# A change to a kernel

A Trainium2 kernel in raw Bass. Each change is traced through the code before it is run; then its result is given, and at the end why.

## The inputs

From the reference program:

~~~python
kernel_name = 'mk_xattn_ffn_d4_seqx_r8_7e9906'
~~~

The reference program's inputs, by name, type and shape:

~~~text
x: float32 [8, 128, 256]
ctx_2048: float32 [8, 128, 256]
L0_xattn_ln_w: float32 [256]
L0_xattn_ln_b: float32 [256]
L0_xattn_wq: float32 [2048, 256]
L0_xattn_wq_scale: float32 []
L0_xattn_q_in_scale: float32 [256]
L0_xattn_wqx: float32 [2048, 256]
L0_xattn_wqx_scale: float32 []
L0_xattn_qx_in_scale: float32 [256]
L0_xattn_wk: float32 [1024, 256]
L0_xattn_wk_scale: float32 []
L0_xattn_k_in_scale: float32 [256]
L0_xattn_wv: float32 [1024, 256]
L0_xattn_wv_scale: float32 []
L0_xattn_v_in_scale: float32 [256]
L0_xattn_w_kv_x: float32 [2048, 256]
L0_xattn_qln_w: float32 [128]
L0_xattn_qln_b: float32 [128]
L0_xattn_kln_w: float32 [128]
L0_xattn_kln_b: float32 [128]
L0_xattn_qxln_w: float32 [128]
L0_xattn_qxln_b: float32 [128]
L0_xattn_kxln_w: float32 [128]
L0_xattn_kxln_b: float32 [128]
L0_xattn_wproj: float32 [256, 4096]
L0_xattn_proj_w_scale: float32 []
L0_xattn_proj_in_scale: float32 []
L0_xattn_proj_smooth: float32 [4096]
L0_ffn_gate_weight: float32 [32, 256]
L0_ffn_gate_up_proj: float32 [32, 192, 256]
L0_ffn_down_proj: float32 [32, 256, 96]
L0_ffn_layer_alpha: float32 []
L1_xattn_q_w: float32 [256, 2048]
L1_xattn_q_b: float32 [2048]
L1_xattn_k_w: float32 [256, 2048]
L1_xattn_k_b: float32 [2048]
L1_xattn_v_w: float32 [256, 2048]
L1_xattn_v_b: float32 [2048]
L1_xattn_ki_w: float32 [256, 2048]
L1_xattn_ki_b: float32 [2048]
L1_xattn_vi_w: float32 [256, 2048]
L1_xattn_vi_b: float32 [2048]
L1_xattn_o_w: float32 [2048, 256]
L1_xattn_o_b: float32 [256]
L1_xattn_nq_s: float32 [2048]
L1_xattn_nkt_s: float32 [2048]
L1_xattn_nki_s: float32 [2048]
L1_ffn_Wr: float32 [256, 8]
L1_ffn_br: float32 [8]
L1_ffn_Wd: float32 [8, 256, 16]
L1_ffn_bd: float32 [8, 16]
L1_ffn_Wu: float32 [8, 16, 256]
L1_ffn_bu: float32 [8, 256]
L2_xattn_Wh: float32 [2, 128, 128]
L2_xattn_wg_w: float32 [256, 256]
L2_xattn_wo_w: float32 [256, 256]
L2_xattn_gn_gamma: float32 [256]
L2_xattn_gn_beta: float32 [256]
L2_ffn_w1: float32 [1024, 256]
L2_ffn_w2: float32 [256, 1024]
L3_xattn_Wq: float32 [256, 2048]
L3_xattn_Wk: float32 [256, 512]
L3_xattn_Wv: float32 [256, 512]
L3_xattn_Wo: float32 [2048, 256]
L3_xattn_q_norm_w: float32 [128]
L3_xattn_k_norm_w: float32 [128]
L3_ffn_gate_w: float32 [8, 256]
L3_ffn_w1: float32 [8, 256, 176]
L3_ffn_w2: float32 [8, 176, 256]
L3_ffn_w3: float32 [8, 256, 176]
L3_ffn_sw1: float32 [256, 176]
L3_ffn_sw2: float32 [176, 256]
L3_ffn_sw3: float32 [256, 176]
~~~

## The kernel

This version passes the check below. Parts that the changes do not touch are left out, as marked.

~~~python
from contextlib import ExitStack, contextmanager
import concourse.bass as bass
import numpy as np
from concourse import mybir
from concourse.alu_op_type import AluOpType as ALU
F32 = mybir.dt.float32
F32R = mybir.dt.float32r
BF16 = mybir.dt.bfloat16
U16 = mybir.dt.uint16
ACT = mybir.ActivationFunctionType
X = mybir.AxisListType.X
P = 128
TILES = 8
D = 256
KC = D // P
BANK = 512
HU = BANK // P
# ... lines 18 to 22 left out
EARLY, FIRST_UP = 2, 3
# ... lines 24 to 32 left out
    def sem(self, name):
        return self.nc.alloc_semaphore(name=name)
# ... lines 35 to 62 left out
    at, start = {}, 0
    for name, n in list(VECTORS.items()) + [(s, 1) for s in SCALARS]:
        at[name] = (start, n)
# ... lines 66 to 101 left out
def token_moments(v, res, src, tiles):
    v.drain()
    for i, t in enumerate(tiles):
        v.bn_stats(res.stats[:, i, :], tile_of(src, t))
    v.drain()
    for i, t in enumerate(tiles):
        v.bn_aggr(res.moments[:, t, :], res.stats[:, i, :])
    v.drain()
def march(vts, steps, work):
    last = max(s for _, due in work for s in due)
    for g in range(vts * steps + last):
        for function, due in work:
            for k, s in enumerate(due):
                b, left = divmod(g - s, steps)
# ... lines 116 to 118 left out
    def __init__(self, mem, name, per_tile, before=0):
        self.sem = mem.sem(name)
        self.per_tile, self.before = per_tile, before
    def at(self, b, count):
        return b * self.per_tile + count - self.before
    def wait(self, eng, value):
        if value > 0:
            eng.wait_ge(self.sem, value)
def layer0_attention(nc, top, res, w, before):
    PASSES, VTS = 2, 2 * TILES
    UNITS = [("k", 0), ("q", 0), ("k", 1), ("q", 1), ("v", 0), ("q", 2), ("v", 1), ("q", 3)]
    STEPS = len(UNITS)
    NORMED = [i for i, unit in enumerate(UNITS) if unit[0] != "v"]
    PLAIN = [i for i, unit in enumerate(UNITS) if unit[0] == "v"]
    QUERY = [i for i, unit in enumerate(UNITS) if unit[0] == "q"]
# ... lines 134 to 137 left out
    with phase_memory(nc, "l0a") as mem:
# ... lines 139 to 279 left out
        def _(pe):
# ... lines 281 to 289 left out
            def project(b, i):
# ... lines 291 to 293 left out
                if G >= 3:
                    pb, pi = divmod(G - 3, STEPS)
# ... lines 296 to 310 left out
                else:
# ... lines 312 to 314 left out
                    for c in range(KC):
                        for n, part in enumerate(parts):
# ... lines 317 to 350 left out
            def project_out(b, a):
# ... lines 352 to 355 left out
                for h in range(HU):
                    for n, part in enumerate(wp):
# ... lines 358 to 371 left out
            def first_up(k):
# ... lines 373 to 379 left out
                n, up = divmod(k, 2)
# ... lines 381 to 390 left out
        def _(v):
# ... lines 392 to 401 left out
            for i, (scale, weight) in enumerate((("qx", "wqx"), ("q", "wq"), ("k", "wk"), ("v", "wv"))):
# ... lines 403 to 405 left out
            for p, name in enumerate(("qxln", "qln")):
                for i, part in enumerate("wb"):
# ... lines 408 to 445 left out
            def low(n):
                kind, u, core = chunk_kind(n)
                v.wait_ge(w_high, n + 1)
                cols = slice(u * BANK, (u + 1) * BANK)
# ... lines 450 to 468 left out
            def quantise(b, i):
                b += 1
                core, t = divmod(b, TILES)
# ... lines 472 to 475 left out
                part = slice(i * D, (i + 1) * D)
# ... lines 477 to 498 left out
            def round_mixed(b, a):
                mixed.wait(v, mixed.at(b, a + 1))
                mixed_taken.wait(v, mixed_taken.at(b, a))
                first = a * HU if b >= TILES else 16 + a * HU
                v.tensor_tensor(y16[:].rearrange("p (h n) -> p h n", h=HU), heads(mix_bank),
                                along(inv_smooth[:, first:first + HU], P), ALU.mult).then_inc(mixed_read.sem, 1)
                split(y16[:], m16[:], BANK, lambda: cat_done.wait(v, cat_done.at(b, a))).then_inc(cat_split.sem, 1)
            def add_to_x(b, _):
                projected_out.wait(v, projected_out.at(b, NA))
                xt = res.x[:, b % TILES, :]
                v.scalar_tensor_tensor(xt, out_bank[:, 0:D], out_scale[:, 0:1], xt, ALU.mult, ALU.add)\
# ... lines 510 to 545 left out
        def _(act):
# ... lines 547 to 557 left out
            def high(n):
                kind, u, core = chunk_kind(n)
                cols = slice(u * BANK, (u + 1) * BANK)
# ... lines 561 to 572 left out
            def out_high(p, a):
# ... lines 574 to 576 left out
                rows_of = slice(a * HU, (a + 1) * HU)
                act.activation(wp[0][:, rows_of, :], raw_p[:, rows_of, :], ACT.Copy).then_inc(p_high, 1)
# ... lines 579 to 647 left out
        def _(g):
# ... lines 649 to 658 left out
            def quantise(b, i):
# ... lines 660 to 665 left out
                part = slice(i * D, (i + 1) * D)
# ... lines 667 to 678 left out
            def out_low(p, a):
                g.wait_ge(p_high, p * NA + a + 1)
                rows_of = slice(a * HU, (a + 1) * HU)
                g.tensor_tensor(wp[1][:, rows_of, :], raw_p[:, rows_of, :], wp[0][:, rows_of, :].bitcast(F32),
# ... lines 683 to 695 left out
class Gate:
    def __init__(self, mem, res, name, n, weights, norm, bank):
        self.res, self.n, self.weights, self.norm, self.bank = res, n, weights, norm, bank
# ... lines 699 to 718 left out
    def softmax(self, v, bias=None):
        v.wait_ge(self.logits_made, 1)
        logits = self.view()
        if bias is not None:
# ... lines 723 to 733 left out
    def share(self, v, values, out, floor=None):
        v.tensor_reduce(self.row[0][:], values, X, ALU.add)
        v.drain()
        if floor is not None:
# ... lines 738 to 755 left out
    def top_two(self, v):
        first, second, rest, scratch = (w[:] for w in self.work)
        self.first_largest(v, self.probs[:], first, scratch)
        v.scalar_tensor_tensor(rest, first, -2.0, self.probs[:], ALU.mult, ALU.add)
        v.drain()
        self.first_largest(v, rest, second, scratch)
        v.tensor_tensor(first, first, second, ALU.add)
        v.drain()
        v.tensor_tensor(scratch, first, self.probs[:], ALU.mult)
        v.drain()
        return scratch
def layer0_experts(nc, top, res, w, bias, before):
    E, NCH, INTER = 32, 24, 96
    HALVES, HALF = 2, 4 * P
    NF = HALVES * NCH
    LAG = 10
    DEEP = LAG + 1
# ... lines 773 to 780 left out
    NEXT_ROWS, NEXT = [NCH + LAG + 3, NCH + LAG + 4], [NCH + LAG + 5, NCH + LAG + 6]
# ... lines 782 to 787 left out
    with phase_memory(nc, "l0f") as mem:
# ... lines 789 to 794 left out
        product = mem.sb("product", [DEEP, HALF])
        hidden = mem.sb("hidden", [2, HALF])
# ... lines 797 to 821 left out
        hidden_done = Steady(mem, "l0f_hidden_done", 1)
# ... lines 823 to 829 left out
        gate_banks, up_banks, late_bank, down_banks = res.banks[0:2], res.banks[2:4], res.banks[5], res.banks[6:8]
        w_gate, w_up, w_down, w_route = (res.place["l0_" + k] for k in ("e_gate", "e_up", "e_down", "route"))
        block = mem.ctx.enter_context(nc.Block())
        @block.sync
        def _(sp):
            wide = E * 96 // PIECES
            for i in range(PIECES):
                cols = slice(i * wide, (i + 1) * wide)
# ... lines 838 to 840 left out
        def _(pe):
# ... lines 842 to 878 left out
            def up_products(n, _):
                h, j = divmod(n, NCH)
# ... lines 881 to 885 left out
                for bank, weights in ((gate_banks[n % 2], w_gate), (up_banks[n % 2], w_up)):
                    if weights is w_up and n < FIRST_UP:
                        weights = res.first_up
                    elif weights is w_up and h == 0 and (j == FIRST_UP or j % (NCH // PIECES) == 0):
                        pe.wait_ge(up_loaded[j // (NCH // PIECES)], 16)
# ... lines 891 to 894 left out
            def down_products(n, _):
                h, j = divmod(n, NCH)
                hidden_done.wait(pe, hidden_done.at(n, 1))
# ... lines 898 to 901 left out
                for t in range(4):
                    mm = pe.matmul(down_banks[t // 2][:, (t % 2) * D:(t % 2 + 1) * D], hidden[:, n % 2, t * P:(t + 1) * P],
                                   w_down[:, j, :], start=(j == 0 and t % 2 == 0), stop=(j == NCH - 1),
                                   skip_group_check=True)
                mm.then_inc(down_made.sem, 1)
            march(NF, 1, [(once(LOGITS, gate_logits), [0]), (up_products, [0]), (once(TURN_WEIGHTS, turn_weights), [0]),
                          (once(PAIRS, turn_later), [0]), (down_products, [LAG + 1]),
                          (once(NEXT, turn_next), [0])])
            product_done.wait(pe, product_done.at(NF - 1, 1))
# ... lines 911 to 915 left out
        def _(act):
# ... lines 917 to 940 left out
            def spread_weights(n, _):
                h, j = divmod(n, NCH)
                if j == 0:
                    act.wait_ge(weights_out, 16 * (h + 1))
                hidden_done.wait(act, hidden_done.at(n - RING, 1))
                row = j * P
                while row < (j + 1) * P:
                    e = row // INTER
                    rows_of = min((e + 1) * INTER, (j + 1) * P) - row
                    act.dma_start(spread[row - j * P:row - j * P + rows_of, n % RING, :],
                                  res.l0_weights[e:e + 1, h * HALF:(h + 1) * HALF].broadcast_to([rows_of, HALF]))\
                       .then_inc(spread_in[n % RING], 16)
                    row += rows_of
# ... lines 954 to 959 left out
            march(NF, 1, [(silu_of, [0]), (once(KEPT, keep_logits), [0]), (once(SHIFT, exponentials), [0]),
# ... lines 961 to 963 left out
        def _(v):
            def token_rows(tiles):
                for t in tiles:
# ... lines 967 to 971 left out
            def normalise(values, out, floor=None):
                v.tensor_reduce(row[0][:], values, X, ALU.add)
                v.drain()
                if floor is not None:
# ... lines 976 to 1046 left out
            def multiply(n, _):
                silu_done.wait(v, silu_done.at(n, 1))
                hidden_done.wait(v, hidden_done.at(n - DEEP, 1))
                v.tensor_tensor(product[:, n % DEEP, :], silu[:, n % 2, :], up_banks[n % 2][:], ALU.mult)\
                 .then_inc(product_done.sem, 1)
            def weigh(n, _):
                v.wait_ge(spread_in[n % RING], 32 * (n // RING + 1))
                down_made.wait(v, down_made.at(n - 2, 1))
                v.tensor_tensor(hidden[:, n % 2, :], product[:, n % DEEP, :], spread[:, n % RING, :], ALU.mult)\
                 .then_inc(hidden_done.sem, 1)
            def add_to_x(h):
                down_made.wait(v, down_made.at((h + 1) * NCH - 1, 1))
                for k in range(2):
                    xt = res.x[:, 4 * h + 2 * k:4 * h + 2 * k + 2, :].rearrange("p a n -> p (a n)")
                    v.tensor_tensor(xt, xt, down_banks[k][:], ALU.add).then_inc(x_done, 1)
# ... lines 1062 to 1072 left out
            march(NF, 1, [(weigh, [LAG]), (multiply, [0]), (once(SHIFT, shift_logits), [0]),
# ... lines 1074 to 1076 left out
                          (once(SPLIT, finish_weights), [0]), (once([NCH - 1, NF - 1], add_to_x), [LAG + 1]),
# ... lines 1078 to 1102 left out
def layer1_attention(nc, top, res, w, bias, before):
    EPS, PAIR = 1e-6, 2 * P
    PAIRS, GROUPS, NU, NA, HALF = TILES // 2, 4, 8, 8, 4 * P
    PERIODS = PAIRS + 1
    STEPS = 24
# ... lines 1108 to 1117 left out
    ring_units = sorted([(s, 1, ("k", u)) for u, s in enumerate(KEYS)] + [(s, 1, ("q", u)) for u, s in enumerate(QUERIES)]
                        + [(s, 1, ("v", u)) for u, s in enumerate(VALUES)]
# ... lines 1120 to 1125 left out
    last_units = [unit for _, unit in sorted([(s, ("k3", t)) for t, s in enumerate(L3_KEYS)]
                                             + [(s, ("v3", t)) for t, s in enumerate(L3_VALUES)]
                                             + [(s, ("t3", t)) for t, s in enumerate(L3_TURNED)]
                                             + [(s, ("k2", n)) for n, s in enumerate(L2_KEYS)])]
    with phase_memory(nc, "l1a") as mem:
# ... lines 1131 to 1257 left out
        def _(pe):
            def project(kind, p, u):
# ... lines 1260 to 1269 left out
                elif kind == "v":
                    g, tt = divmod(u, 2)
# ... lines 1272 to 1341 left out
            def project_l2_keys(p, n):
                if p < PAIRS:
                    return
                h, half = divmod(n, 2)
# ... lines 1346 to 1350 left out
            def score(period, j):
                p, (g, tt) = period - 1, divmod(j, 2)
# ... lines 1353 to 1372 left out
            def mix(period, j):
                p, (g, tt) = period - 1, divmod(j, 2)
# ... lines 1375 to 1383 left out
            def project_out(period, j):
                p, (g, tt) = period - 1, divmod(j, 2)
# ... lines 1386 to 1392 left out
                for h in range(HU):
                    mm = pe.matmul(out_bank[:, tt * D:(tt + 1) * D], mixed_t[:, j % 2, h * P:(h + 1) * P],
                                   weights["o"][:, g * HU + h, :], start=(j == 0 and h == 0),
                                   stop=(g == GROUPS - 1 and h == HU - 1), skip_group_check=True)
# ... lines 1397 to 1404 left out
        def _(v):
# ... lines 1406 to 1433 left out
            def keep_values(p, u):
                if p == PAIRS:
                    return
                g, tt = divmod(u, 2)
# ... lines 1438 to 1512 left out
            def add_to_x(period, _):
# ... lines 1514 to 1517 left out
                xt = res.x[:, 2 * p:2 * p + 2, :]
                v.tensor_tensor(xt, xt, bias.rows["o"].unsqueeze(1).broadcast_to([P, 2, D]), ALU.add)
                v.drain()
                v.tensor_tensor(xt, xt, out_bank[:].rearrange("p (a n) -> p a n", a=2), ALU.add).then_inc(x_done.sem, 1)
# ... lines 1522 to 1543 left out
        def _(act):
# ... lines 1545 to 1603 left out
            def keep_l2_keys(p, n):
                if p == PAIRS:
                    h, half = divmod(n, 2)
# ... lines 1607 to 1637 left out
            def query_rstd(p, _):
                if p < PAIRS:
                    q_var_ready.wait(g, q_var_ready.at(p, 1))
                    g.tensor_tensor(q_rstd[:], q_var[:], res.minus_half[:, 0:2], ALU.pow).then_inc(q_rstd_ready.sem, 1)
            def l3_key_rstd(p, t):
                if p == PAIRS:
                    l3_var_ready.wait(g, t + 1)
                    l3_rows_normed.wait(g, t - 1)
                    g.tensor_tensor(l3_rstd[:, t % 2, :], l3_var[:, t % 2, :], res.minus_half[:, 0:HU], ALU.pow)\
                     .then_inc(l3_rstd_ready.sem, 1)
            def scale_probs(period, j):
                p = period - 1
                if p < 0:
                    return
                inv_ready.wait(g, inv_ready.at(p, j + 1))
                pr = heads(probs[:, j % 2, :])
                g.tensor_tensor(pr, pr, along(row_inv[:, j, :], P), ALU.mult).then_inc(probs_ready.sem, 1)
            def f_token_rstd(period, _):
                if period == PAIRS:
                    g.wait_ge(f_var_ready, 1)
                    g.tensor_tensor(res.f_rstd[:, 0:F_TILES], res.f_var[:, 0:F_TILES], res.minus_half[:, 0:F_TILES], ALU.pow)\
                     .then_inc(f_rstd_ready, 1)
            march(PERIODS, STEPS, [(scale_probs, later(SCORE, 2)), (f_token_rstd, [STEPS - 8]), (key_rstd, later(KEY_SUM, 1)),
                                   (query_rstd, later(QUERY_SUM, 1)), (add_keys, KEYS), (add_queries, QUERIES),
                                   (l3_key_rstd, L3_KEYS)])
def layer3(nc, top, res, w, out):
    EPS = 1e-6
    NA, STEPS = 4, 8
    UNIT = [0, 2, 4, 6]
    NORM = [5]
    E, WIDTH, HALVES, HALF = 8, 176, 2, 4 * P
    TOTAL, RING = (E + 1) * WIDTH, 4
    CHUNKS = [(c, min(P, TOTAL - c)) for c in range(0, TOTAL, P)]
    NCH = len(CHUNKS)
    NF = HALVES * NCH
    SIDE = P // 2
    FIRST_UP = TILES * STEPS - 1
    DOWN, DEEP = 7, 8
    VTS = (FIRST_UP + NF + DOWN) // STEPS + 1
    F_VAR = [(t + 2) * STEPS + 1 for t in range(TILES - 2)] + [65, 69]
    F_ROWS = [(t + 2) * STEPS + 3 for t in range(TILES - 2)] + [66, 70]
    F_TURN = [(t + 2) * STEPS + 4 for t in range(TILES - 2)] + [67, 71]
# ... lines 1680 to 1686 stand in the diff
        keys, values = res.l3_keys, res.l3_values
        rows = mem.sb("rows", [2, D])
        xn_t, q_rows, squares = res.l3_xn_t, res.l3_q_rows, res.l3_squares
        q_t = mem.sb("q_t", [2, BANK])
        probs = mem.sb("probs", [2, BANK])
        probs_t = mem.sb("probs_t", [2, BANK])
        mixed_t = mem.sb("mixed_t", [2, BANK])
        stats = mem.sb("stats", [6])
        moments = mem.sb("moments", [2, 2])
        token_var = mem.sb("token_var", [2])
        token_rstd = mem.sb("token_rstd", [2])
        q_var = mem.sb("q_var", [2, HU])
        q_scale = mem.sb("q_scale", [NA, HU])
        neg_max = mem.sb("neg_max", [2, HU])
        exp_bias = mem.sb("exp_bias", [2, HU])
        row_sum = mem.sb("row_sum", [2, HU])
        row_inv = mem.sb("row_inv", [2, HU])
        f_xn_t = mem.sb("f_xn_t", [KC, TILES * P])
        f_rows = mem.sb("f_rows", [2, D])
        f_moments = mem.sb("f_moments", [TILES, 2])
        f_var = mem.sb("f_var", [2])
        f_rstd = mem.sb("f_rstd", [2])
        weight = mem.sb("weight", [4, E + 1])
        weight_t = mem.sb("weight_t", [TILES * P])
        spread = mem.sb("spread", [RING, HALF])
        silu = mem.sb("silu", [2, HALF])
        product = mem.sb("product", [2, HALF])
        logits = mem.sb("logits", [4, E])
        shares = mem.sb("shares", [4, E])
        first, second, rest, scratch = (mem.sb(f"gate_work{i}", [4, E]) for i in range(4))
        row = [mem.sb(f"gate_row{i}", [4]) for i in range(2)]
        f_var_ready = Steady(mem, "l3f_var_ready", 1)
        f_rstd_ready = Steady(mem, "l3f_rstd_ready", 1)
        f_rows_ready = Steady(mem, "l3f_rows_ready", 1)
        f_rows_turned = Steady(mem, "l3f_rows_turned", 1)
        f_xn_ready = Steady(mem, "l3f_xn_ready", 1)
        logits_made = Steady(mem, "l3f_logits_made", 1)
        logits_kept = Steady(mem, "l3f_logits_kept", 1)
        shifted = Steady(mem, "l3f_shifted", 1)
        gate_exp_done = Steady(mem, "l3f_gate_exp_done", 1)
        weight_ready = Steady(mem, "l3f_weight_ready", 1)
        weight_turned = Steady(mem, "l3f_weight_turned", 1)
        weight_t_ready = Steady(mem, "l3f_weight_t_ready", 1)
        weights_out = mem.sem("l3f_weights_out")
        up_made = Steady(mem, "l3f_up_made", 1)
        silu_done = Steady(mem, "l3f_silu_done", 1)
        spread_in = [mem.sem(f"l3f_spread_in{i}") for i in range(RING)]
# ... lines 1734 to 1739 stand in the diff
        rows_ready = Steady(mem, "l3a_rows_ready", 1, 1)
        rows_turned = Steady(mem, "l3a_rows_turned", 1, 1)
        xn_ready = Steady(mem, "l3a_xn_ready", 1, 1)
        projected = Steady(mem, "l3a_projected", NA, EARLY_QUERIES)
        rows_kept = Steady(mem, "l3a_rows_kept", NA, 1)
        squared = Steady(mem, "l3a_squared", NA, 1)
        var_ready = Steady(mem, "l3a_var_ready", NA)
        scale_ready = Steady(mem, "l3a_scale_ready", NA)
        turned = Steady(mem, "l3a_turned", NA, 1)
        q_kept = Steady(mem, "l3a_q_kept", NA)
        scored = Steady(mem, "l3a_scored", NA)
        bias_ready = Steady(mem, "l3a_bias_ready", NA)
        exp_done = Steady(mem, "l3a_exp_done", NA)
        inv_ready = Steady(mem, "l3a_inv_ready", NA)
        probs_ready = Steady(mem, "l3a_probs_ready", NA)
        probs_turned = Steady(mem, "l3a_probs_turned", NA)
        probs_t_ready = Steady(mem, "l3a_probs_t_ready", NA)
        mixed = Steady(mem, "l3a_mixed", NA)
        mixed_t_ready = Steady(mem, "l3a_mixed_t_ready", NA)
        projected_out = Steady(mem, "l3a_projected_out", NA)
        x_done = Steady(mem, "l3a_x_done", 1)
        q_bank, turn_bank, score_bank = res.banks[0:2], res.banks[2], res.banks[3:5]
        probs_bank, mix_bank, out_bank = res.banks[5], res.banks[6], res.banks[7]
        w_q, w_o = res.place["l3_w_q"], res.place["l3_w_o"]
        w_gate_up, w_down, w_route = (res.place["l3_" + k] for k in ("e_gate_up", "e_down", "route"))
        gate_banks, up_banks, late_bank, down_banks = res.banks[0:2], res.banks[2:4], res.banks[5], res.banks[6:8]
        hidden = [view(res.wa, start + i * HALF, HALF) for start in (16384, 22528) for i in range(DEEP // 2)]
        def f_bank(t):
            return turn_bank if t < TILES - 2 else late_bank
        def gate_bank(h):
            return turn_bank if h == 0 else late_bank
        def rows_of(j):
            m = CHUNKS[j][1]
            return slice(0, P) if m == P else slice(SIDE, SIDE + m)
        def experts_of(j):
            col, m = CHUNKS[j]
            edges = [col] + [c for c in range(0, TOTAL, WIDTH) if col < c < col + m] + [col + m]
            return [(a // WIDTH, rows_of(j).start + a - col, rows_of(j).start + b - col) for a, b in zip(edges, edges[1:])]
        def spread_after(n):
            return 32 * len([i for i in range(n % RING, n + 1, RING) if len(experts_of(i % NCH)) == 2]) \
                + 16 * len([i for i in range(n % RING, n + 1, RING) if len(experts_of(i % NCH)) == 1])
        def chunk_at(b, k):
            n = b * STEPS + k - FIRST_UP
            return n if 0 <= n < NF else None
        def attention(function, made=0):
            def of_tile(b, k):
                if b < TILES and not (b == 0 and k < made):
                    function(b, k)
            return of_tile
        def once(steps, function):
            def at_step(b, k):
                if b * STEPS + k in steps:
                    function(steps.index(b * STEPS + k))
            return at_step
        every = range(STEPS)
# ... lines 1795 to 1805 stand in the diff
                if j == 0:
                    weight_t_ready.wait(sp, weight_t_ready.at(h, 1))
                    sp.dma_start(res.l3_weights[:, half], weight_t[0:E + 1, half]).then_inc(weights_out, 16)
                    sp.wait_ge(weights_out, 16 * (h + 1))
                hidden_done.wait(sp, hidden_done.at(n - RING, 1))
                for e, first, last in experts_of(j):
                    sp.dma_start(spread[first:last, n % RING, :],
# ... lines 1813 to 1821 stand in the diff
                t = b + 1
                if t == TILES:
                    return
                rows_ready.wait(pe, rows_ready.at(t, 1))
                if b >= 0:
                    q_kept.wait(pe, q_kept.at(b, 3))
                for c in range(KC):
                    mm = pe.transpose(turn_bank[:, c * P:(c + 1) * P], rows[:, t % 2, c * P:(c + 1) * P], res.ident[:])
                mm.then_inc(rows_turned.sem, 1)
            def project(b, a):
                if a == 0:
                    xn_ready.wait(pe, xn_ready.at(b, 1))
                rows_kept.wait(pe, rows_kept.at(b, a - 1))
                for c in range(KC):
                    mm = pe.matmul(q_bank[a % 2][:], xn_t[:, b % 2, c, :], w_q[:, c, a * BANK:(a + 1) * BANK],
                                   start=(c == 0), stop=(c == KC - 1))
                mm.then_inc(projected.sem, 1)
            def turn(b, a):
                rows_kept.wait(pe, rows_kept.at(b, a + 1))
                q_kept.wait(pe, q_kept.at(b, a))
                if a == 0:
                    xn_ready.wait(pe, xn_ready.at(b, 1))
                if a == 3:
                    xn_ready.wait(pe, xn_ready.at(min(b + 1, TILES - 1), 1))
                if a == 1 and b == TILES - 1:
                    weight_t_ready.wait(pe, weight_t_ready.at(0, 1))
                if a == 2 and 2 <= b:
                    f_xn_ready.wait(pe, f_xn_ready.at(b - 2, 1))
                for h in range(HU):
                    mm = pe.transpose(turn_bank[:, h * P:(h + 1) * P], q_rows[:, a % 2, h * P:(h + 1) * P], res.ident[:])
                mm.then_inc(turned.sem, 1)
            def score(b, a):
                q_kept.wait(pe, q_kept.at(b, a + 1))
                exp_done.wait(pe, exp_done.at(b, a - 1))
                for h in range(HU):
                    mm = pe.matmul(score_bank[a % 2][:, h * P:(h + 1) * P], q_t[:, a % 2, h * P:(h + 1) * P],
                                   keys[:, b, a * P:(a + 1) * P], start=True, stop=True)
                mm.then_inc(scored.sem, 1)
            def turn_probs(b, a):
                probs_ready.wait(pe, probs_ready.at(b, a + 1))
                probs_t_ready.wait(pe, probs_t_ready.at(b, a))
                for h in range(HU):
# ... lines 1864 to 1892 left out
                f_xn_ready.wait(pe, f_xn_ready.at(4 * h + 3, 1))
                if h == 0:
                    pe.wait_ge(res.loaded["l3_route"], 16)
                for t in range(4):
                    for c in range(KC):
                        mm = pe.matmul(gate_bank(h)[:, D + t * E:D + (t + 1) * E], f_xn_t[:, c, (4 * h + t) * P:(4 * h + t + 1) * P],
                                       w_route[:, c, :], start=(c == 0), stop=(c == KC - 1))
                mm.then_inc(logits_made.sem, 1)
            def turn_weights(h):
                weight_ready.wait(pe, weight_ready.at(h, 1))
                if h == 0:
                    q_kept.wait(pe, q_kept.at(TILES - 1, 1))
                for t in range(4):
                    mm = pe.transpose(gate_bank(h)[0:E + 1, t * P:(t + 1) * P], weight[:, t, :], res.ident[:])
                mm.then_inc(weight_turned.sem, 1)
            def up_products(b, k):
                n = chunk_at(b, k)
                if n is None:
                    return
                h, j = divmod(n, NCH)
                col, m = CHUNKS[j]
                if n == 0:
                    pe.wait_ge(res.loaded["l3_e_gate_up"], 16)
                    rows_kept.wait(pe, rows_kept.at(TILES - 1, NA - 1))
                if n == 1:
                    rows_kept.wait(pe, rows_kept.at(TILES - 1, NA))
                if j == 0:
                    f_xn_ready.wait(pe, f_xn_ready.at(4 * h + 3, 1))
                silu_done.wait(pe, silu_done.at(n - 2, 1))
                hidden_done.wait(pe, hidden_done.at(n - 2, 1))
                if m < P:
                    for c in range(KC):
                        mm = pe.matmul(gate_banks[n % 2][:], w_gate_up[:, c, 2 * col:2 * col + P],
                                       f_xn_t[:, c, h * HALF:(h + 1) * HALF], start=(c == 0), stop=(c == KC - 1))
                    mm.then_inc(up_made.sem, 1)
                    return
                for i, bank in enumerate((gate_banks[n % 2], up_banks[n % 2])):
                    if i == 1 and n == 0:
                        q_kept.wait(pe, q_kept.at(TILES - 1, NA))
                    if i == 1 and n == 1:
                        exp_done.wait(pe, exp_done.at(TILES - 1, NA - 1))
                    for c in range(KC):
# ... lines 1935 to 1946 stand in the diff
                    mixed_t_ready.wait(pe, mixed_t_ready.at(TILES - 1, NA))
                    x_done.wait(pe, x_done.at(TILES - 1, 1))
# ... lines 1949 to 1957 stand in the diff
            project(0, 2)
            score(0, 1)
            turn_probs(0, 0)
            project(0, 3)
            march(VTS, STEPS, [(attention(score, 2), later(UNIT, 2)), (attention(turn_probs, 1), later(UNIT, 4)),
                               (attention(turn, 2), later(UNIT, 1)), (attention(mix), later(UNIT, 5)),
                               (attention(project, NA), UNIT), (once(F_TURN, f_turn_rows), every),
# ... lines 1965 to 1970 stand in the diff
                t = b + 1
                if t == TILES:
                    return
                i = t % 2
                v.drain()
                v.bn_stats(stats[:], res.x[:, t, :])
                v.drain()
                v.bn_aggr(moments[:, i, :], stats[:])
                v.drain()
                token_rstd_ready.wait(v, token_rstd_ready.at(t, 0))
                v.tensor_scalar(token_var[:, i:i + 1], moments[:, i, 1:2], 1e-5, None, ALU.add).then_inc(token_var_ready.sem, 1)
            def token_rows(b, _):
                t = b + 1
                if t == TILES:
                    return
                i = t % 2
                token_rstd_ready.wait(v, token_rstd_ready.at(t, 1))
                rows_turned.wait(v, rows_turned.at(t - 1, 0))
                v.tensor_scalar(rows[:, i, :], res.x[:, t, :], moments[:, i, 0:1], token_rstd[:, i:i + 1],
                                ALU.subtract, ALU.mult).then_inc(rows_ready.sem, 1)
            def keep_rows(b, a):
                projected.wait(v, projected.at(b, a + 1))
                turned.wait(v, turned.at(b, a - 1))
                squared.wait(v, squared.at(b, a - 1))
                v.tensor_copy(q_rows[:, a % 2, :], q_bank[a % 2][:]).then_inc(rows_kept.sem, 1)
            def variance(b, a):
                squared.wait(v, squared.at(b, a + 1))
                scale_ready.wait(v, scale_ready.at(b, a - 1))
                v.tensor_reduce(q_var[:, a % 2, :], squares[:], X, ALU.add).then_inc(var_ready.sem, 1)
            def keep_queries(b, a):
                turned.wait(v, turned.at(b, a + 1))
                scored.wait(v, scored.at(b, a - 1))
                v.tensor_copy(q_t[:, a % 2, :], turn_bank[:]).then_inc(q_kept.sem, 1)
            def row_max(b, a):
                scored.wait(v, scored.at(b, a + 1))
                scale_ready.wait(v, scale_ready.at(b, a + 1))
                exp_done.wait(v, exp_done.at(b, a - 1))
                v.tensor_reduce(neg_max[:, a % 2, :], heads(score_bank[a % 2]), X, ALU.max, negate=True)
                v.drain()
                v.tensor_tensor(exp_bias[:, a % 2, :], neg_max[:, a % 2, :], q_scale[:, a, :], ALU.mult)\
                 .then_inc(bias_ready.sem, 1)
            def row_inverse(b, a):
# ... lines 2013 to 2015 left out
            def add_to_x(b, _):
                projected_out.wait(v, projected_out.at(b, NA))
                xt = res.x[:, b, :]
                v.tensor_tensor(xt, xt, out_bank[:, 0:D], ALU.add).then_inc(x_done.sem, 1)
# ... lines 2020 to 2036 left out
                v.tensor_tensor(scratch[:], scratch[:], res.rank[:, 0:E].unsqueeze(1).broadcast_to([P, 4, E]), ALU.mult)
                v.drain()
                v.tensor_reduce(row[1][:], scratch[:], X, ALU.max)
                v.drain()
                v.tensor_tensor(chosen, scratch[:], along(row[1][:], E), ALU.is_equal)
                v.drain()
            def shift_logits(h):
                logits_kept.wait(v, logits_kept.at(h, 1))
                v.tensor_reduce(row[0][:], logits[:], X, ALU.max, negate=True)
                v.drain()
                v.tensor_tensor(logits[:], logits[:], along(row[0][:], E), ALU.add).then_inc(shifted.sem, 1)
            def share_gates(h):
                gate_exp_done.wait(v, gate_exp_done.at(h, 1))
                v.tensor_reduce(row[0][:], shares[:], X, ALU.add)
                v.drain()
                v.reciprocal(row[1][:], row[0][:])
                v.drain()
                v.tensor_tensor(shares[:], shares[:], along(row[1][:], E), ALU.mult)
                v.drain()
            def choose_first(h):
                first_largest(shares[:], first[:])
                v.scalar_tensor_tensor(rest[:], first[:], -2.0, shares[:], ALU.mult, ALU.add)
                v.drain()
            def choose_second(h):
                first_largest(rest[:], second[:])
                v.tensor_tensor(first[:], first[:], second[:], ALU.add)
                v.drain()
                weight_turned.wait(v, weight_turned.at(h, 0))
                v.tensor_tensor(weight[:, :, 0:E], first[:], shares[:], ALU.mult)
                v.memset(weight[:, :, E:E + 1], 1.0)
                v.drain()
            def finish_weights(h):
                v.engine_nop().then_inc(weight_ready.sem, 1)
            def multiply(b, k):
                n = chunk_at(b, k)
                if n is None:
                    return
                r = rows_of(n % NCH)
                up_bank = up_banks[n % 2] if r.start == 0 else gate_banks[n % 2]
                silu_done.wait(v, silu_done.at(n, 1))
                v.tensor_tensor(product[r, n % 2, :], silu[r, n % 2, :], up_bank[r, :], ALU.mult)
                v.drain()
# ... lines 2079 to 2084 stand in the diff
                    xt = res.x[:, 4 * h + 2 * k:4 * h + 2 * k + 2, :].rearrange("p a n -> p (a n)")
                    v.tensor_tensor(xt, xt, down_banks[k][:], ALU.add).then_inc(f_x_done.sem, 1)
            variance(0, 0)
            keep_queries(0, 0)
            keep_rows(0, 1)
            march(VTS, STEPS, [(attention(row_max), later(UNIT, 2)), (attention(keep_queries, 1), later(UNIT, 1)),
                               (attention(row_inverse), later(UNIT, 3)), (attention(keep_rows, 2), UNIT),
                               (attention(variance, 1), UNIT), (attention(token_variance), [1]),
                               (attention(token_rows), [3]), (attention(add_to_x), [UNIT[-1] + 7]),
                               (once(F_VAR, f_variance), every), (once(F_ROWS, f_token_rows), every),
                               (once(SHIFT, shift_logits), every), (once(SHARE, share_gates), every),
# ... lines 2096 to 2101 stand in the diff
                t = b + 1
                if t == TILES:
                    return
                rows_turned.wait(act, rows_turned.at(t, 1))
                projected.wait(act, projected.at(t - 1, 0))
                act.activation(xn_t[:, t % 2, :, :], turn_bank[:, 0:D].rearrange("p (c n) -> p c n", c=KC), ACT.Copy)\
                   .then_inc(xn_ready.sem, 1)
            def square(b, a):
                rows_kept.wait(act, rows_kept.at(b, a + 1))
                var_ready.wait(act, var_ready.at(b, a))
                act.activation(squares[:, :, 0:P], heads(q_rows[:, a % 2, :]), ACT.Square).then_inc(squared.sem, 1)
            def exponentials(b, a):
                bias_ready.wait(act, bias_ready.at(b, a + 1))
                probs_turned.wait(act, probs_turned.at(b, a - 1))
                inv_ready.wait(act, inv_ready.at(b, a - 1))
                for h in range(HU):
                    done = act.activation(probs[:, a % 2, h * P:(h + 1) * P], score_bank[a % 2][:, h * P:(h + 1) * P],
                                          ACT.Exp, scale=q_scale[:, a, h:h + 1], bias=exp_bias[:, a % 2, h:h + 1],
                                          accum_out=row_sum[:, a % 2, h:h + 1])
                done.then_inc(exp_done.sem, 1)
            def keep_probs(b, a):
                probs_turned.wait(act, probs_turned.at(b, a + 1))
                mixed.wait(act, mixed.at(b, a - 1))
                act.activation(probs_t[:, a % 2, :], probs_bank[:], ACT.Copy).then_inc(probs_t_ready.sem, 1)
            def keep_mixed(b, a):
                mixed.wait(act, mixed.at(b, a + 1))
                projected_out.wait(act, projected_out.at(b, a - 1))
                act.activation(mixed_t[:, a % 2, :], mix_bank[:], ACT.Copy).then_inc(mixed_t_ready.sem, 1)
            def keep_logits(h):
                logits_made.wait(act, logits_made.at(h, 1))
                act.activation(logits[:].rearrange("p t e -> p (t e)"), gate_bank(h)[:, D:D + 4 * E], ACT.Copy)                   .then_inc(logits_kept.sem, 1)
            def keep_weights(h):
                weight_turned.wait(act, weight_turned.at(h, 1))
                act.activation(weight_t[0:E + 1, h * HALF:(h + 1) * HALF], gate_bank(h)[0:E + 1, :], ACT.Copy).then_inc(weight_t_ready.sem, 1)
            def keep_f_xn(t):
                f_rows_turned.wait(act, f_rows_turned.at(t, 1))
                act.activation(f_xn_t[:, :, t * P:(t + 1) * P], f_bank(t)[:, 0:D].rearrange("p (c n) -> p c n", c=KC),
                               ACT.Copy).then_inc(f_xn_ready.sem, 1)
            def gate_exponentials(h):
                shifted.wait(act, shifted.at(h, 1))
                act.activation(shares[:], logits[:], ACT.Exp).then_inc(gate_exp_done.sem, 1)
            def silu_of(b, k):
                n = chunk_at(b, k)
                if n is None:
                    return
                r, m = rows_of(n % NCH), CHUNKS[n % NCH][1]
                up_made.wait(act, up_made.at(n, 1))
                hidden_done.wait(act, hidden_done.at(n - 2, 1))
# ... lines 2150 to 2183 left out
class TernaryWeights:
    EPS = 1e-5
    def __init__(self, mem, res):
        self.res = res
# ... lines 2188 to 2197 left out
    def sum_squares(self, act, squares):
        for i, key in enumerate(("l2_w1", "l2_w2")):
# ... lines 2200 to 2223 left out
def layer1_adapters_to_layer2(nc, top, res, w, ternary, loads, late_loads):
    E, ANNEALED = 8, 3.0 * (1.0 - 1 / 625)
# ... lines 2226 to 2229 left out
    HALVES, HALF, PAIRS, WIDE = 2, 4 * P, TILES // 2, 2 * P
    NEXT_MOMENTS, NEXT_ROWS, NEXT_XN, NEXT_KEEP = 3, 4, 5, 7
    NEXT_TURN, NEXT_PROJECT, NEXT_QUERIES = 6, [7, 11], 9
    with phase_memory(nc, "mid") as mem:
        f_xn_t, f_rows, k_t = view(res.wb, 0, KC, TILES * P), res.f_rows, res.l2_keys
        relu, hidden, weight_t = (view(res.wb, start, HALVES, HALF) for start in (5120, 2048, 3072))
# ... lines 2236 to 2240 left out
        f_var, f_rstd, LAST = res.f_var, res.f_rstd, slice(TILES - 2, TILES)
# ... lines 2242 to 2290 left out
        hidden_done = mem.sem("mid_hidden_done")
        up_made = mem.sem("mid_up_made")
        f_x_done = mem.sem("mid_f_x_done")
# ... lines 2294 to 2338 left out
        w_down, w_up, w_route = (res.place[k] for k in ("l1_f_down", "l1_f_up", "l1_route"))
# ... lines 2340 to 2347 left out
        value_parts = [(h, half) for half in range(HALVES) for h in range(2)]
# ... lines 2349 to 2367 left out
        def _(pe):
# ... lines 2369 to 2390 left out
            def down(h):
                if h == 0:
                    pe.wait_ge(res.loaded["l1_f_down"], 16)
                for c in range(KC):
                    mm = pe.matmul(wide_banks[h][:], w_down[:, c, :], f_xn_t[:, c, h * HALF:(h + 1) * HALF],
                                   start=(c == 0), stop=(c == KC - 1))
                mm.then_inc(down_made, 1)
            def project_values(n):
                h, half = value_parts[n]
                if n == 0:
                    pe.wait_ge(f_x_done, PAIRS)
# ... lines 2402 to 2419 left out
            def up(p):
                h = p // 2
                pe.wait_ge(hidden_done, h + 1)
                if p >= 2:
                    pe.wait_ge(f_x_done, p - 1)
                for i in range(2):
                    out = up_banks[p % 2][:, i * D:(i + 1) * D]
                    at = ((2 * p + i) % 4) * P
                    pe.matmul(out, hidden[:, h, at:at + P], w_up[:, 0, :], start=True, stop=False)
                    mm = pe.matmul(out, weight_t[:, h, at:at + P], up_bias[:], start=False, stop=True)
                mm.then_inc(up_made, 1)
            def turn_rows(p):
                pe.wait_ge(rows_ready, p + 1)
                if p < 2:
                    pe.wait_ge(hidden_done, 2)
# ... lines 2435 to 2458 left out
            def scores(p):
# ... lines 2460 to 2462 left out
                for h in range(2):
                    for t in (2 * p, 2 * p + 1):
                        mm = pe.matmul(score_bank[:, h * P:(h + 1) * P], k_t[:, h, t * P:(t + 1) * P],
                                       q_t[:, h, t * P:(t + 1) * P], start=(h == 0 and t == 0),
                                       stop=(t == TILES - 1), skip_group_check=True)
# ... lines 2468 to 2572 left out
            for h in range(HALVES):
# ... lines 2574 to 2577 left out
            for h in range(HALVES):
# ... lines 2579 to 2632 left out
        def _(act):
# ... lines 2634 to 2643 left out
            for h in range(HALVES):
                act.wait_ge(down_made, h + 1)
                act.activation(relu[:, h, :], wide_banks[h][:], ACT.Relu, bias=res.col("L1_ffn_bd")).then_inc(relu_done, 1)
            for h in range(HALVES):
# ... lines 2648 to 2740 left out
        def _(v):
# ... lines 2742 to 2746 left out
            def add_pair(p):
                v.wait_ge(up_made, p + 1)
                xt = res.x[:, 2 * p:2 * p + 2, :].rearrange("p a n -> p (a n)")
                v.tensor_tensor(xt, xt, up_banks[p % 2][:], ALU.add).then_inc(f_x_done, 1)
                token_moments(v, res, res.x, [2 * p, 2 * p + 1])
                pair = slice(2 * p, 2 * p + 2)
# ... lines 2753 to 2757 left out
            v.tensor_scalar(f_var[:, LAST], res.moments[:, LAST, 1], 1e-5, None, ALU.add).then_inc(f_var_ready, 1)
# ... lines 2759 to 2765 left out
            for h in range(HALVES):
                v.wait_ge(relu_done, h + 1)
                v.wait_ge(spread, h + 1)
                v.tensor_tensor(hidden[:, h, :], relu[:, h, :], pair_banks[h][:], ALU.mult).then_inc(hidden_done, 1)
# ... lines 2770 to 2788 left out
            def mix_moments(p):
                tiles = (2 * p, 2 * p + 1)
                v.wait_ge(mix_made, p + 1)
                for t in tiles:
                    v.bn_stats(stats[:, t, :], mix_banks[p][:, (t % 2) * D:(t % 2 + 1) * D])
                v.drain()
                for t in tiles:
# ... lines 2796 to 2804 left out
            def add_to_x(p):
                v.wait_ge(out_made, p + 1)
                xt = res.x[:, 2 * p:2 * p + 2, :].rearrange("p a n -> p (a n)")
                v.tensor_tensor(xt, xt, out_banks[p % 2][:], ALU.add).then_inc(x_done, 1)
                token_moments(v, res, res.x, [2 * p, 2 * p + 1])
                pair = slice(2 * p, 2 * p + 2)
                v.tensor_scalar(in_var[:, pair], res.moments[:, pair, 1], T_EPS, None, ALU.add).then_inc(in_var_ready, 1)
            def round_in(p):
                pair, tiles = slice(2 * p, 2 * p + 2), (2 * p, 2 * p + 1)
# ... lines 2814 to 2823 left out
                for t in tiles:
# ... lines 2825 to 2893 left out
        def _(g):
            g.wait_ge(f_var_ready, 1)
            g.tensor_tensor(f_rstd[:, LAST], f_var[:, LAST], res.minus_half[:, LAST], ALU.pow).then_inc(f_rstd_ready, 1)
# ... lines 2897 to 2899 left out
            for p in range(PAIRS):
                pair = slice(2 * p, 2 * p + 2)
# ... lines 2902 to 2905 left out
            for p in range(PAIRS):
                pair = slice(2 * p, 2 * p + 2)
# ... lines 2908 to 2912 left out
            for p in range(PAIRS):
                pair = slice(2 * p, 2 * p + 2)
# ... lines 2915 to 2940 left out
def build(nc, w, out, phases):
    with ExitStack() as ctx:
        top = Memory(nc, ctx)
        res = Resident(top)
        res.loaded = {n: top.sem(n + "_loaded") for n in PLACES}
        res.place = {}
        place_all(res, "b")
        res.first_xn_t, res.first_up = view(res.wb, 6400, KC, 4 * P), view(res.wb, 7424, KC, FIRST_UP * P)
        if phases >= 1:
            def expert_loads(sp):
                loader(res, w, "l0_route", "l0_e_gate")(sp)
                sp.dma_start(res.first_up[:], w["l0_e_up"][:, :, 0:FIRST_UP * P]).then_inc(res.first_up_loaded, 16)
            layer0_attention(nc, top, res, w, expert_loads)
        res.wa = top.sb("weights_a", [24576])
        place_all(res, "a")
        res.l2_keys, res.f_rows = view(res.wb, 6144, 2, TILES * P), view(res.wa, 10240, TILES, D)
        res.l3_keys, res.l3_values = view(res.wa, 12288, TILES, BANK), view(res.wa, 18432, TILES, BANK)
# ... lines 2958 to 2967 left out
        res.l3_squares = top.sb("l3_squares", [HU, P + 1])
# ... lines 2969 to 3056 left out
~~~

## The check

Each version is built for the chip and then run in the instruction-level simulator with its race detector on. The run must end, and the outputs must be finite and agree with the reference within bounds. A version can fail by a data race, a semaphore race, a deadlock, NaN or inf, wrong values, a read of memory that it has not written, or a refusal by the build. The simulator fills memory that was never written with NaN and refuses most reads of bytes that still belong to an earlier tile. The race detector takes semaphore waits and drains, with what follows from them, as order. Queue order serves between TensorE's matmuls and transposes, except in the row-tile case below; on another engine it does not order a compute instruction's write after an earlier compute instruction's read, whatever the distance. It also counts as data races, when nothing orders them, two engines on one PSUM bank and 32-partition quadrant, reads included; two matmuls from different row tiles of one tiling mode into one bank and quadrant; and two Pool instructions in which different Q7 cores both read or both write the same 16 partitions, the cores being counted from each operand's start partition. A wait on an engine's compute instruction covers its earlier compute instructions. Most reads of SBUF or PSUM bytes last written under another tensor's name are refused, padding included.

## Change 1, to the kernel above

~~~diff
--- before.py
+++ after.py
@@ -1680,7 +1680,9 @@
     LOGITS = [F_TURN[4], 72]
     SHIFT, SHARE, FIRST, SECOND, SPLIT = [53, 72], [54, 73], [55, 73], [56, 74], [57, 74]
     TURN_WEIGHTS = [SPLIT[0] + 1, 75]
-    ADD = [FIRST_UP + (h + 1) * NCH - 1 + DOWN for h in range(HALVES)]
+    ADD = [FIRST_UP + NCH - 1 + DOWN]
+    LAST = NF - DOWN
+    LAST_TILES = [(0, 1), (2,), (3,)]
     def later(due, n):
         return [s + n for s in due]
     with phase_memory(nc, "l3a") as mem:
@@ -1734,6 +1736,8 @@
         hidden_done = Steady(mem, "l3f_hidden_done", 1)
         down_made = Steady(mem, "l3f_down_made", 1)
         f_x_done = Steady(mem, "l3f_x_done", 2)
+        last_down_made = mem.sem("l3f_last_down_made")
+        last_x_done = mem.sem("l3f_last_x_done")
         written = mem.sem("written")
         token_var_ready = Steady(mem, "l3a_token_var_ready", 1, 1)
         token_rstd_ready = Steady(mem, "l3a_token_rstd_ready", 1, 1)
@@ -1795,11 +1799,8 @@
         block = mem.ctx.enter_context(nc.Block())
         @block.sync
         def _(sp):
-            def store(h):
-                for k in range(2):
-                    f_x_done.wait(sp, f_x_done.at(h, k + 1))
-                    tiles = slice(4 * h + 2 * k, 4 * h + 2 * k + 2)
-                    sp.dma_start(out[:, tiles, :], res.x[:, tiles, :]).then_inc(written, 16)
+            def store(tiles):
+                sp.dma_start(out[:, tiles, :], res.x[:, tiles, :]).then_inc(written, 16)
             for n in range(NF):
                 h, j = divmod(n, NCH)
                 half = slice(h * HALF, (h + 1) * HALF)
@@ -1813,9 +1814,13 @@
                                  res.l3_weights[e:e + 1, half].broadcast_to([last - first, HALF]))\
                       .then_inc(spread_in[n % RING], 16)
                 if n == NCH + DOWN + RING - 1:
-                    store(0)
-            store(1)
-            sp.wait_ge(written, 16 * 2 * HALVES)
+                    for k in range(2):
+                        f_x_done.wait(sp, f_x_done.at(0, k + 1))
+                        store(slice(2 * k, 2 * k + 2))
+            for k, tiles in enumerate(LAST_TILES):
+                sp.wait_ge(last_x_done, k + 1)
+                store(slice(4 + tiles[0], 5 + tiles[-1]))
+            sp.wait_ge(written, 16 * (2 + len(LAST_TILES)))
         @block.tensor
         def _(pe):
             def turn_rows(b, _):
@@ -1935,12 +1940,17 @@
                         mm = pe.matmul(bank[:], w_gate_up[:, c, i * (NCH - 1) * P + col:i * (NCH - 1) * P + col + P], f_xn_t[:, c, h * HALF:(h + 1) * HALF],
                                        start=(c == 0), stop=(c == KC - 1))
                 mm.then_inc(up_made.sem, 1)
+            def down_product(n, t):
+                h, j = divmod(n, NCH)
+                r = rows_of(j)
+                return pe.matmul(down_banks[t // 2][:, (t % 2) * D:(t % 2 + 1) * D], hidden[n % DEEP][r, t * P:(t + 1) * P],
+                                 w_down[r, j, :], start=(j == 0 and t % 2 == 0), stop=(j == NCH - 1),
+                                 skip_group_check=True)
             def down_products(b, k):
                 n = chunk_at(b, k)
-                if n is None:
+                if n is None or n >= LAST:
                     return
                 h, j = divmod(n, NCH)
-                r = rows_of(j)
                 hidden_done.wait(pe, hidden_done.at(n, 1))
                 if n == 0:
                     pe.wait_ge(res.loaded["l3_e_down"], 16)
@@ -1949,9 +1959,7 @@
                 if j == 0:
                     f_x_done.wait(pe, f_x_done.at(h, 0))
                 for t in range(4):
-                    mm = pe.matmul(down_banks[t // 2][:, (t % 2) * D:(t % 2 + 1) * D], hidden[n % DEEP][r, t * P:(t + 1) * P],
-                                   w_down[r, j, :], start=(j == 0 and t % 2 == 0), stop=(j == NCH - 1),
-                                   skip_group_check=True)
+                    mm = down_product(n, t)
                 mm.then_inc(down_made.sem, 1)
             score(0, 0)
             turn(0, 1)
@@ -1965,6 +1973,12 @@
                                (once(LOGITS, gate_logits), every), (once(TURN_WEIGHTS, turn_weights), every),
                                (attention(turn_rows), NORM), (attention(project_out), later(UNIT, 6)),
                                (up_products, every), (down_products, later(every, DOWN))])
+            for tiles in LAST_TILES:
+                for n in range(LAST, NF):
+                    hidden_done.wait(pe, hidden_done.at(n, 1))
+                    for t in tiles:
+                        mm = down_product(n, t)
+                mm.then_inc(last_down_made, 1)
         @block.vector
         def _(v):
             def token_variance(b, _):
@@ -2079,6 +2093,13 @@
                 v.wait_ge(spread_in[n % RING], spread_after(n))
                 down_made.wait(v, down_made.at(n - DEEP, 1))
                 v.tensor_tensor(hidden[n % DEEP][r, :], product[r, n % 2, :], spread[r, n % RING, :], ALU.mult)                 .then_inc(hidden_done.sem, 1)
+            def last_add_to_x(k):
+                tiles = LAST_TILES[k]
+                v.wait_ge(last_down_made, k + 1)
+                xt = res.x[:, 4 + tiles[0]:5 + tiles[-1], :].rearrange("p a n -> p (a n)")
+                first = (tiles[0] % 2) * D
+                v.tensor_tensor(xt, xt, down_banks[tiles[0] // 2][:, first:first + len(tiles) * D], ALU.add)\
+                 .then_inc(last_x_done, 1)
             def f_add_to_x(h):
                 down_made.wait(v, down_made.at((h + 1) * NCH - 1, 1))
                 for k in range(2):
@@ -2096,6 +2117,8 @@
                                (once(FIRST, choose_first), every), (once(SECOND, choose_second), every),
                                (once(SPLIT, finish_weights), every), (multiply, later(every, 1)),
                                (once(ADD, f_add_to_x), every)])
+            for k in range(len(LAST_TILES)):
+                last_add_to_x(k)
         @block.scalar
         def _(act):
             def keep_xn(b, _):
~~~

### Trace

1. Hunks, in order.
- Constants: `ADD` keeps only the step of half 0; `LAST = NF - DOWN` and `LAST_TILES = [(0, 1), (2,), (3,)]` are new.
- Two new semaphores, `last_down_made` and `last_x_done`.
- Sync: `store` takes a tile slice; its `f_x_done` wait moves to the caller.
- Sync: half 0 is stored as before; half 1 goes in three stores, each behind `last_x_done`; the final `written` count changes.
- TensorE: the matmul moves into `down_product(n, t)`; `down_products` returns for `n >= LAST`.
- TensorE: the `t` loop calls `down_product`.
- TensorE: a tail after `march` runs chunks `LAST` to `NF - 1` grouped by tile into `down_banks`, with one `last_down_made` increment per group.
- VectorE: `last_add_to_x(k)` reads `down_banks` and adds into `res.x`.
- VectorE: three calls of it after `march`.

2. Numbers. `TOTAL` = 9 × 176 = 1584. `CHUNKS` holds 12 chunks of 128 and one of 48, so `NCH` = 13, `NF` = 26, `LAST` = 19. `FIRST_UP` = 63 and `ADD` = [82]. `down_banks` = `res.banks[6:8]`. `D` = 256 fp32 columns, so tiles 0 and 1 fill bank 6, tile 2 takes columns 0:256 of bank 7, and tile 3 takes columns 256:512 of bank 7. Every output spans 128 partitions, all four quadrants.

3. Are the `down_made` counts still reachable? It now ends at 19, from n = 0 to 18. `multiply` waits `down_made.at(n - DEEP, 1)` = n − 7. The largest value, at n = 25, is 18. `f_add_to_x(0)` waits `at(12, 1)` = 13. `f_add_to_x(1)`, with its wait for 26, is no longer called. Both remaining waits lie within 19.

4. Are the `f_x_done` counts reachable? It now ends at 2. TensorE waits `f_x_done.at(h, 0)` at j = 0, which is 0 for h = 0 and 2 for h = 1 (n = 13, below `LAST`). Sync waits for 1 and 2. The store trigger `n == NCH + DOWN + RING - 1` is n = 23, inside `range(26)`. All of these are met.

5. Are the `hidden` slots safe in the tail? Chunks 19 to 25 use slots n % 8 = 3, 4, 5, 6, 7, 0, 1, seven distinct slots. Chunk 25 overwrites slot 1, last read by chunk 17; the wait for `down_made` ≥ 18 covers it. Chunk 19 writes slot 3, last read by chunk 11, behind `down_made` ≥ 12. No chunk after 25 exists, so the slots hold through all three groups. Each tail matmul follows `hidden_done.wait(pe, hidden_done.at(n, 1))`, values 20 to 26.

6. Can the tail deadlock? `hidden_done` = 26 needs `silu_done`, `spread_in` and `down_made` ≥ 18. All `up_products` and `down_products` for n ≤ 18 are issued inside `march`, ahead of the tail. The last `multiply` is at step 63 + 25 + 1 = 89, within `VTS` × 8 = 96 steps. The sync queue issues spread DMAs for n = 24 and 25 after the half 0 stores, which need only `f_x_done` = 2. The chain has no cycle.

7. Does the reordering break accumulation? For h = 1, `start=True` occurs only at n = 13, with t = 0 (bank 6) and t = 2 (bank 7). The Trainium skill, "PSUM — Partial Sum Buffer", states that such a matmul clears the written-bits of its whole bank on the quadrants written. So t = 1 and t = 3 at n = 13 overwrite and set their bits. In the tail j runs 6 to 12, `start` is false, and every matmul adds. Each tile still receives chunks 13 to 25 once, in ascending order. The sums are unchanged.

8. The short chunk. n = 25 has j = 12, m = 48 and `rows_of` = 64:112. In group (2,), that matmul writes bank 7 and is now directly followed by n = 19, t = 3, with rows 0:128, also into bank 7. The rule concerns different row tiles of one tiling mode. The 48-row matmul starts at row 64, while its neighbours span all 128 rows, which is a different tiling. All short matmuls start at row 64. How the detector classes this pair is not printed, and it is not counted as a fault.

9. The increments of `last_down_made`. Each rides on the last matmul of a group. The Trainium skill, "TensorE: Matmul & The Clock Gate", states that matmuls start and end in program order, so value k + 1 means group k has finished. The values 1, 2 and 3 come from one engine, and each wait has one meaning.

10. Group 0 against its reader. `last_add_to_x(0)` waits `last_down_made` ≥ 1 and reads `down_banks[0][:, 0:512]`, bank 6. TensorE has by then moved to group (2,), which writes bank 7 only, and it never returns to bank 6. These are different banks, so there is no collision.

11. Group 1 against group 2. `last_add_to_x(1)` has tiles (2,) and `first` = 0, waits `last_down_made` ≥ 2, and reads `down_banks[1][:, 0:256]`, bank 7. After that increment TensorE starts group (3,), seven matmuls into `down_banks[1][:, 256:512]`, also bank 7, all quadrants. Does anything order the two?
- The only wait in the tail loop is `hidden_done.wait(pe, hidden_done.at(n, 1))`. Its values were reached during group 0, by instructions that precede `last_add_to_x` on VectorE.
- TensorE has no wait on `last_x_done`.
- VectorE waits for 2, not 3, so its read is not placed after group 2.

The read and the writes are unordered in both directions. The columns are disjoint, but the check counts two engines on one bank and quadrant as a race. The PSUM page also states that a different address in the same bank and quadrant still collides. This is a data race, present on every schedule.

12. `last_add_to_x(2)` has `first` = 256, waits for 3, and reads bank 7 columns 256:512 after the final matmul. It is ordered.

13. Operands and `res.x`. Each add has one SBUF input and one PSUM input, which is legal on VectorE. The slices are tiles 4:6 (512 columns), 6:7 and 7:8 (256 each), matching the PSUM widths. The three adds write disjoint tiles. Their earlier writer is `add_to_x`, separated by the `v.drain()` calls in `multiply`. The earlier reads in `f_token_rows` are among the lines left out; the same drains follow those steps.

14. Stores. `store(slice(4, 6))`, `slice(6, 7)` and `slice(7, 8)` wait for `last_x_done` 1, 2 and 3, each incremented by the add that writes those tiles. Five DMAs give `written` = 80, and the wait is 16 × (2 + 3) = 80, the full count, so only all completions meet it. Two more semaphores are a small growth.

15. Weighing. Counts, slots, sums and stores close. Step 8 leaves a possible row-tile question, which would also be a data race. The certain fault is step 11: VectorE reads bank 7 for tile 2 while TensorE accumulates tile 3 into bank 7 with no wait between them. The forecast is a failure by a PSUM bank conflict near the end of `layer3`.

Verdict before the run: it fails with a data race (chance of passing: 5 in 100).

### Result

The version failed with a data race.

~~~text
PsumBankConflict: PSUM bank conflict (core 0): DVE READ(bank7) and the earlier PE WRITE(bank7) both use PSUM bank 7, partitions 0-31, and nothing orders them: the earlier instruction is PE instruction #4594 and engine DVE is only synchronized with PE instructions through #4588.
Prior Instruction I-14998 :  PE Matmult wait:S[l3f_hidden_done]>=25 out=[dt.float32@bank7_set+256:[[512, 128], [1, 256]]] in=[dt.float32@all_weights_a_set+11008:[[24576, 128], [1, 256]], dt.float32@all_weights_a_set+16768:[[24576, 128], [1, 128]]] start_tensor_calc=False stop_tensor_calc=False tile_size=(128, 128) tile_position=(0, 0) 
Current Instruction I-15992 : DVE TensorTensor wait:S[l3f_last_down_made]>=2 out=[dt.float32@all_x_set+1536:[[2048, 128], [1, 256]]] in=[dt.float32@all_x_set+1536:[[2048, 128], [1, 256]], dt.float32@bank7_set:[[512, 128], [1, 256]]] op=AluOpType.add  update:S[l3f_last_x_done]++1
~~~

## Trying a fix

Step 11 found it: #4588 is the last matmul of group (2,), and PE #4594 (I-14998, `hidden_done` ≥ 25) is chunk 24 of tile 3, in bank 7 at +256. I-15992, waiting for `last_down_made` ≥ 2, reads bank 7. Groups must respect banks.

~~~diff
--- before.py
+++ after.py
@@ -1683,5 +1683,5 @@
     ADD = [FIRST_UP + NCH - 1 + DOWN]
     LAST = NF - DOWN
-    LAST_TILES = [(0, 1), (2,), (3,)]
+    LAST_TILES = [(0, 1), (2, 3)]
     def later(due, n):
         return [s + n for s in due]
~~~

Each group now owns one bank, and bank 7 is read only after every matmul has finished. The second add covers 512 columns and `res.x` tiles 6:8; four stores give `written` = 64, which the derived wait asks for. The short chunk's matmul into bank 7 now ends TensorE's tail, so no full-row matmul follows it there, which removes step 8's doubt. A left-out line that expects other counts is the remaining, small risk. Chance of passing: 93 in 100.

The patched version passed the check.

The run confirms that the regrouping cures the race; it was not run on a chip. Given up is tile 2's own add and store beside tile 3's matmuls; bank 6 keeps its overlap. "Groups must respect banks" is too strong: a wait on `last_x_done` before tile 3 would also order them. "which removes step 8's doubt" is false: in both banks, chunk 24's 128-row matmuls still precede chunk 25's 48-row ones.

## Why change 1 failed

The deciding rule is that two engines may not use one PSUM bank and 32-partition quadrant without order, whatever the columns. It comes from the check and the Trainium skill, "PSUM — Partial Sum Buffer". Before the change, `f_add_to_x` read bank 7 only after `down_made` covered the whole half. If the two overlap in time on a chip, that page reports a collision error and mostly wrong reads, even at disjoint columns.

The trace in hindsight. Step 11 decided it. Step 6 has a false number: `VTS` = (63 + 26 + 7) // 8 + 1 = 13, so `VTS` × 8 is 104, not 96; step 89 still lies within it, so the conclusion stands. Step 8 left the row-tile question open on unprinted detector behaviour. The patched version still puts the 48-row matmuls of n = 25 after the 128-row ones of n = 24 in bank 7, with only a `hidden_done` wait between them, so the checker likely does not count such a pair; that settles nothing about the chip. Step 13 rested on left-out lines for the earlier reads of `res.x`; the patched version adds into the same tiles and passed.

To carry over. When a tail is split into groups so that VectorE reads one group's PSUM result while TensorE accumulates the next, map each group to its bank. Where groups share a bank and quadrant, even at disjoint columns, either the later matmuls must wait for the read, or the read must wait for the last of those matmuls, as in the patch.
